# A change to a kernel

A Trainium2 kernel in raw Bass. Each change is traced through the code before it is run; then its result is given, and at the end why.

## The inputs

From the reference program:

~~~python
kernel_name = 'mk_adaln_d2_jaxref_r4_0eeb25'
~~~

The reference program's inputs, by name, type and shape:

~~~text
L0_attn_x: float32 [16, 1024, 256]
L0_attn_W_ret: float32 [256, 256]
L0_attn_b_ret: float32 [256]
L0_attn_ln1_scale: float32 [256]
L0_attn_ln1_bias: float32 [256]
L0_attn_W1: float32 [256, 1024]
L0_attn_b1: float32 [1024]
L0_attn_W2: float32 [1024, 256]
L0_attn_b2: float32 [256]
L0_attn_ln2_scale: float32 [256]
L0_attn_ln2_bias: float32 [256]
L0_ffn_norm_weight: float32 [256]
L0_ffn_router_weight: float32 [16, 256]
L0_ffn_router_bias: float32 [16]
L0_ffn_fc1_weight: float32 [16, 1024, 256]
L0_ffn_fc1_bias: float32 [16, 1024]
L0_ffn_fc2_weight: float32 [16, 256, 1024]
L0_ffn_fc2_bias: float32 [16, 256]
L0_c: float32 [16, 256]
L0_wmod: float32 [256, 1536]
L1_attn_W_pe: float32 [16, 62]
L1_attn_b_pe: float32 [62]
L1_attn_stt_energy: float32 [1, 16, 1, 31]
L1_attn_W_fc: float32 [256, 256]
L1_attn_gamma: float32 [256]
L1_attn_beta: float32 [256]
L1_ffn_W1: float32 [256, 1024]
L1_ffn_b1: float32 [1024]
L1_ffn_W2: float32 [1024, 256]
L1_ffn_b2: float32 [256]
L1_c: float32 [16, 256]
L1_wmod: float32 [256, 1536]
~~~

## The kernel

This version passes the check below. Parts that the changes do not touch are left out, as marked.

~~~python
from contextlib import ExitStack
from dataclasses import dataclass
import concourse.bass as bass
from concourse import mybir
F32 = mybir.dt.float32
F32R = mybir.dt.float32r
BF16 = mybir.dt.bfloat16
I32 = mybir.dt.int32
U32 = mybir.dt.uint32
ALU = mybir.AluOpType
ACT = mybir.ActivationFunctionType
AX_X = mybir.AxisListType.X
P = 128
BANK = 512
TOP_FIRST, TOP_ROUNDS, BIAS_ROUND = 4, 16, 22
EXTRA = {TOP_FIRST + TOP_ROUNDS - 1: ["gate_top"], BIAS_ROUND + 3: ["fc2_bias"]}
RANKS = [f"ranks{n}" for n in range(4)]
SETUP = {
    "tensor": ["mod_product0", "cols_turned0"] + [f"mod_product{n}" for n in range(1, 6)] + ["cols_turned1"] + [f"logits_turned{n}" for n in range(4)]
    + [f"counted_all{n}" for n in range(1, 33)] + ["ties_summed", "rows_summed"] + [f"taken_turned{n}" for n in range(4)],
    "scalar": ["c_tanh0", "c_tanh1", "mlp_high0", "mlp_high1"] + [f"logits_copied{n}" for n in range(4)] + ["gate_exp"] + [f"l1_mlp_high{n}" for n in range(4)],
    "vector": ["router_zero", "minus_half", "c_silu0", "c_silu1", "mod_copied0", "field0", "cols0", "ret_bias"]
    + [f"mod_copied{n}" for n in range(1, 6)] + ["mlp_low0", "field1", "rows0", "bias", "mlp_low1", "cols1", "rows1"]
    + [event for n in range(1, 33) for event in (f"counted{n}", *EXTRA.get(n, ()), f"kept{n}")] + ["compared", "row_totals", *RANKS, "ends"]
    + [f"taken{n}" for n in range(4)] + [f"shares{n}" for n in range(4)] + ["token_share"] + ["rows_split"] + [f"l1_mlp_low{n}" for n in range(4)],
    "pool": ["ident_zero", "ident", "zeros", "bias_zero", "gate_energy", "bias_rows_zero", "exponents", "pads0", "pads1", "windows", "bands"],
}
class Count:
    def __init__(self):
        self.n = 0
    def up(self, by=1):
        self.n += by
        return by
class Banks:
    def __init__(self):
        self.free = {}
    def take(self, pe, bank, sem, value):
        if bank in self.free:
            pe.wait_ge(*self.free[bank])
        self.free[bank] = (sem, value)
# ... lines 41 to 52 left out
def inverse_root(v, step, c, scratch, variance, eps):
    x, half, t, y = (scratch[:, i, :] for i in range(4))
    v.tensor_scalar(x, variance, eps, None, ALU.add)
    v.tensor_scalar(half, variance, -0.5, -0.5 * eps, ALU.mult, ALU.add).then_inc(step, c.up())
# ... lines 57 to 69 left out
def statistics(v, step, c, stats, moments, source, n, eps, scratch):
    for i in range(n):
        v.bn_stats(stats[:, i, :], source(i)).then_inc(step, c.up())
    v.wait_ge(step, c.n)
    for i in range(n):
        v.bn_aggr(moments[:, i, :], stats[:, i, :]).then_inc(step, c.up())
    v.wait_ge(step, c.n)
    return inverse_root(v, step, c, scratch, moments[:, 0:n, 1], eps)
def turn_columns(pe, bank, n, source, ident, sem, rows=P):
    for i in range(n):
        t = pe.transpose(bank[:, i * rows:(i + 1) * rows], source(i), ident[0:rows, 0:rows])
    t.then_inc(sem, 1)
class Kernel:
    def __init__(self, nc, A, out, ctx):
        self.nc, self.A, self.out, self.ctx = nc, A, out, ctx
        self.names, self.sems = {}, {}
        self.dve_step, self.stage_end = self.sem("dve_step"), self.sem("stage_end")
# ... lines 87 to 94 left out
        self.TT = 96
        self.NT = -(-self.S // self.TT)
        self.BAND = self.TT * self.HEADS * P
        assert self.D == 2 * P and self.S == 1024 and self.CAP == 1024 and self.E == 16
        self.psum = ctx.enter_context(nc.psum_tensor("bank", [P, 8 * BANK], F32))
        self.banks = [self.psum[:, i * BANK:(i + 1) * BANK] for i in range(8)]
        self.free = Banks()
    def sem(self, name):
        if name not in self.sems:
            self.sems[name] = self.ctx.enter_context(self.nc.semaphore(name))
        return self.sems[name]
    def setup(self, engine, event):
        return self.sem(f"{engine}_setup"), SETUP[engine].index(event) + 1
    def dram(self, name, shape):
        return self.nc.dram_tensor(name, shape, F32, kind="Internal").ap()
    def tile(self, ctx, name, shape, dt=F32):
        self.names[name] = self.names.get(name, 0) + 1
        if self.names[name] > 1:
            name = f"{name}_v{self.names[name]}"
        return ctx.enter_context(self.nc.sbuf_tensor(name, shape, dt))
    def ring(self, ctx, name, n, shape, dt=F32):
        return [self.tile(ctx, f"{name}{i}", shape, dt) for i in range(n)]
    def split_tile(self, ctx, name, shape):
        return Split(self.tile(ctx, name + "_high", shape, F32R), self.tile(ctx, name + "_low", shape, F32R))
    def split_ring(self, ctx, name, n, shape):
        return [self.split_tile(ctx, f"{name}{i}", shape) for i in range(n)]
# ... lines 121 to 141 left out
def product_of_conditions(K, t0, pe, n):
    s, bank = K.sem, MOD_BANKS[n]
# ... lines 144 to 148 left out
def copy_product(K, t0, v, n):
    s = K.sem
# ... lines 151 to 154 left out
def turn_fields(K, t0, pe, l):
    s = K.sem
# ... lines 157 to 161 left out
def copy_columns(K, v, l):
    s = K.sem
    first, width = (0, 4) if l == 0 else (4, 8)
    v.wait_ge(*K.setup("tensor", f"cols_turned{l}"))
    v.tensor_copy(K.cols[:, first:first + width, :].rearrange("p n b -> p (n b)"), K.banks[7][:, 0:width * K.B]).then_inc(s("vector_setup"), 1)
def silu(K, t0, v, c, l):
    s, step = K.sem, K.dve_step
# ... lines 169 to 173 left out
    step = K.dve_step
# ... lines 175 to 186 left out
def make_rows(K, t0, v, c, n):
    s = K.sem
# ... lines 189 to 192 left out
        v.tensor_tensor(rows[:, 0, :], field(K, t0, 0, 2), t0.vec[:, 0, :], ALU.mult)
        v.tensor_tensor(rows[:, 1, :], field(K, t0, 0, 2), t0.vec[:, 1, :], ALU.mult)
        v.tensor_copy(rows[:, 2, :], field(K, t0, 0, 4))
        v.tensor_copy(rows[:, 3, :], field(K, t0, 0, 3)).then_inc(s("vector_setup"), 1)
    else:
        v.tensor_copy(rows[:, 0, :], field(K, t0, 0, 5))
        v.tensor_tensor(rows[:, 1, :], field(K, t0, 1, 2), t0.vec[:, 2, :], ALU.mult)
        v.tensor_tensor(rows[:, 2, :], field(K, t0, 1, 2), t0.vec[:, 3, :], ALU.mult)
        v.tensor_copy(rows[:, 3, :], field(K, t0, 1, 5)).then_inc(s("vector_setup"), 1)
PLACES_B = {
# ... lines 203 to 209 stand in the diff
          (31.6, "take_mlp", 1), (32.3, "columns_one"), (35.3, "gain", 0, 5), (37.3, "gain", 1, 2), (39.3, "gain", 1, 5), (39.35, "rows", 1)]
def order_b(KF):
    plan = []
    def at(place, name, *args):
        plan.append((place % KF, len(plan), name, int(place // KF), args))
    for f in range(KF):
        at(EXPAND_B + f, "expand", f)
        at(PLACES_B["contract"] + f, "contract", f)
    for name, place in PLACES_B.items():
        if name == "contract":
# ... lines 220 to 228 left out
BANKS_B = {"modulate": (2, 0.6), "norm_mid": (2, 3.0), "affine_mid": (2, 0.6), "retain": (1, 0.5), "turn_out": (2, 0.6), "route": (1, 0.5), "expand": (1, 2.2)}
# ... lines 230 to 243 left out
def retention_tiles(K, ctx):
# ... lines 245 to 247 left out
    t.C, t.N, t.PER = t.GT // P, K.T // t.GT, K.S // t.GT
    C, GT = t.C, t.GT
    t.w1, t.w2 = K.split_tile(ctx, "w1", [P, KD, K.F]), K.split_tile(ctx, "w2", [P, KF, D])
    t.w_ret, t.w_router = K.tile(ctx, "w_ret", [P, KD, D]), K.tile(ctx, "w_router", [P, KD, P // C])
    t.ret_bias, t.ln1_scale, t.ln1_bias, t.b1 = (K.tile(ctx, n, [P, k]) for n, k in (("ret_bias", KD), ("ln1_scale", KD), ("ln1_bias", KD), ("b1", KF)))
    t.router_bias = K.tile(ctx, "router_bias", [P, 1])
    t.b2_full, t.b2, t.ones = K.tile(ctx, "b2_full", [P, 2, D]), K.tile(ctx, "b2", [P, 2, D], F32R), K.tile(ctx, "ones", [P, P], F32R)
    t.pick = K.tile(ctx, "b2_pick", [P, 2])
    t.nw_row = K.tile(ctx, "nw_row", [P, D])
    t.half, t.zeros, t.minus_half = K.tile(ctx, "half", [P, 1]), K.tile(ctx, "zeros", [P, K.BAND // P]), K.tile(ctx, "minus_half", [P, C])
    t.x, t.rows = K.ring(ctx, "x", 6, [P, C, D]), K.ring(ctx, "rows_v", 2, [P, 4, D])
    t.xh, t.h1T, t.th = K.tile(ctx, "xh", [P, C, D]), K.tile(ctx, "h1T", [P, KD, GT]), K.tile(ctx, "th", [P, KD, GT])
    t.q, t.r = K.ring(ctx, "q", 2, [P, KD, GT]), K.tile(ctx, "r", [P, KD, GT])
    t.xh2, t.h_full = K.tile(ctx, "xh2_", [P, C, D]), K.ring(ctx, "h_full", 2, [P, GT])
    t.hT = K.split_ring(ctx, "hT", 2, [P, KD, GT])
    t.stats = K.tile(ctx, "stats", [P, C, 6])
    kinds = ("in", "mid", "out", "x1", "rms")
    t.moments = {n: K.tile(ctx, f"moments_{n}", [P, C, 2]) for n in kinds}
    t.var, t.root = ({n: K.tile(ctx, f"{what}_{n}", [P, C]) for n in kinds} for what in ("var", "root"))
    t.less_mean, t.center = ({n: K.tile(ctx, f"{what}_{n}", [P, C]) for n in ("in", "mid")} for what in ("less_mean", "center"))
    t.sumsq = K.ring(ctx, "sumsq", 2, [P, C])
    placed = order_b(KF)
    t.steps, t.bank = [step for _, *step in placed], timed_banks(t.N, placed, KF, BANKS_B, range(6))
    return t
def later_retention_tiles(K, ctx, t):
    C, D = t.C, K.D
    t.gT = K.split_tile(ctx, "gT", [P, SLICES, t.GT])
    t.x1, t.h2, t.xn = (K.ring(ctx, n, 2, [P, C, D]) for n in ("x1_", "h2_", "xn"))
    t.xnT = K.tile(ctx, "xnT", [P, C, D])
    t.square, t.lg = K.tile(ctx, "square", [P, D]), K.ring(ctx, "lg", 2, [P, P])
def retention_sync(K, t, t0, e):
    s, A = K.sem, K.A
# ... lines 280 to 290 left out
    e.dma_start(t0.cT[1][:, :, :], A["L1_cT"].rearrange("(k p) b -> p k b", p=P)).then_inc(s("cond1"), 16)
    e.wait_ge(*K.setup("vector", "router_zero"))
    for dst, src in ((t.w_ret[:, :, :], A["L0_attn_W_ret"].rearrange("(k p) n -> p k n", p=P)),
# ... lines 294 to 299 left out
        e.dma_start(dst, src).then_inc(s("b_weights"), 16)
    e.dma_start(t0.wm[0][:, :, BANK:], wm[0][:, :, BANK:]).then_inc(s("cond_more"), 16)
    e.dma_start(t0.wm[1][:, :, :], wm[1]).then_inc(s("cond_more"), 16)
# ... lines 303 to 309 left out
    for name, i, *args in ordered(t.N, t.steps):
        if name == "load":
            if i >= 6:
                e.wait_ge(s("x1"), i - 5)
# ... lines 314 to 331 left out
        elif name == "residual":
            e.wait_ge(s("x1"), i + 1)
            e.dma_start(x1_dram[i], t.x1[i % 2][:, :, :]).then_inc(s(f"x1_sent{i % 2}"), 16)
        elif name == "turn_out":
            e.wait_ge(s("xn"), i + 1)
            e.dma_start(xn_dram[i], t.xn[i % 2][:, :, :]).then_inc(s(f"xn_sent{i % 2}"), 16)
        elif name == "route":
# ... lines 339 to 342 left out
    for n in range(2):
        for name, parts in (("x1_sent", 1), ("xn_sent", 1), ("lg_sent", t.C)):
            e.wait_ge(s(f"{name}{n}"), 16 * parts * (t.N // 2))
    e.wait_ge(s("zeros_sent"), 16 * (t.N + 2 * K.NT))
    e.wait_ge(s("rows_sent"), 32)
def retention_pool(K, t, t0, e):
    s, D, C = K.sem, K.D, t.C
    e.memset(K.ident[:, :], 0.0).then_inc(s("pool_setup"), 1)
    e.memset(K.zero[:, :], 0.0)
    e.wait_ge(*K.setup("pool", "ident_zero"))
# ... lines 353 to 366 stand in the diff
        b = i // t.PER
        if name == "root_in":
            root_and_center("in", "xh", i)
        elif name == "root_mid":
            root_and_center("mid", "xh2", i)
        elif name == "root_out":
            root("out", "var_out", i)
# ... lines 374 to 380 stand in the diff
                e.wait_ge(s("hT_high"), n + 1)
                e.tensor_tensor(t.hT[i % 2].low[:, k, :], t.h_full[n % 2][:, :], t.hT[i % 2].high[:, k, :], ALU.subtract).then_inc(s("hT_low"), 1)
        elif name == "add_row":
            e.wait_ge(s(f"rows_in{b % 2}"), 16 * (b // 2 + 1))
            e.wait_ge(s("xh"), i + 1)
            e.tensor_tensor(t.x[i % 6][:, :, :], t.x[i % 6][:, :, :], t.rows[b % 2][:, 1:2, :].to_broadcast([P, C, D]), ALU.add).then_inc(s("xr"), 1)
def retention_scalar(K, t, t0, e):
    s, D, C, KD, KF = K.sem, K.D, t.C, K.KD, K.KF
    for l, loaded in enumerate((32, 16)):
        e.wait_ge(s(f"cond{l}"), loaded)
        e.activation(t0.th[l][:, :, :], t0.cT[l][:, :, :], ACT.Tanh, scale=0.5).then_inc(s("scalar_setup"), 1)
    for name, i, *args in ordered(t.N, t.steps):
# ... lines 393 to 397 left out
        elif name in ("norm_in", "norm_mid_end"):
            kind, out, turned = ("in", t.xh, "xh_turned") if name == "norm_in" else ("mid", t.xh2, "xh2_turned")
            e.wait_ge(s(f"center_{kind}"), i + 1)
            if i >= 1:
                e.wait_ge(s(turned), 2 * i)
            for n in range(C):
                source = t.x[i % 6][:, n, :] if kind == "in" else mid_chunk(K, t, i, n)
                m = e.activation(out[:, n, :], source, ACT.Identity, scale=t.root[kind][:, n:n + 1], bias=t.center[kind][:, n:n + 1])
            m.then_inc(s("xh" if kind == "in" else "xh2"), 1)
# ... lines 407 to 442 left out
            bank = K.banks[t.bank["expand", i, f, 0]]
            e.wait_ge(s("g_product"), KF * i + f + 1)
            e.activation(bank[:, :], bank[:, :], ACT.Gelu_apprx_tanh, bias=t.b1[:, f:f + 1]).then_inc(s("g_full"), 1)
            for g in ([f - 1] if f else []) + ([f] if f == KF - 1 else []):
                m = KF * i + g
                e.wait_ge(s("g_full"), m + 1)
                if m >= SLICES:
                    e.wait_ge(s("v_part"), m - SLICES + 1)
                e.copy(t.gT.high[:, g % SLICES, :], K.banks[t.bank["expand", i, g, 0]][:, :]).then_inc(s("gT_high"), 1)
# ... lines 452 to 458 stand in the diff
                e.activation(t.square[:, :], t.h2[i % 2][:, c, :], ACT.Square, scale=D ** -0.5,
                             accum_out=t.sumsq[i % 2][:, c:c + 1]).then_inc(s("sumsq"), 1)
        elif name == "turn_out":
            if i >= 1:
                e.wait_ge(s("lg_product"), i)
            for k in range(KD):
                e.wait_ge(s("xn_turned"), 2 * i + k + 1)
                e.copy(t.xnT[:, k * 2:k * 2 + 2, :].rearrange("p a d -> p (a d)"), K.banks[t.bank["turn_out", i, k]][:, :]).then_inc(s("xnT"), 1)
        elif name == "route":
            e.wait_ge(s("lg_product"), i + 1)
            if i >= 2:
                e.wait_ge(s(f"lg_sent{i % 2}"), 16 * C * (i // 2))
# ... lines 471 to 486 stand in the diff
    v.memset(t.b2_full[:, :, :], 0.0)
    v.memset(t.w_router[:, :, :], 0.0).then_inc(s("vector_setup"), 1)
    v.memset(t.minus_half[:, :], -0.5).then_inc(s("vector_setup"), 1)
    v.memset(t.half[:, :], 0.5).then_inc(step, c.up())
    v.wait_ge(step, c.n)
    v.wait_ge(*K.setup("pool", "ident"))
    v.tensor_scalar(t.ones[:, :], K.ident[:, :], 0.0, 1.0, ALU.mult, ALU.add)
    for l in range(2):
        silu(K, t0, v, c, l)
# ... lines 496 to 500 left out
    def out_chunk(n):
        return K.banks[6 + n // 2][:, (n % 2) * D:(n % 2 + 1) * D]
    for name, i, *args in ordered(t.N, t.steps):
# ... lines 504 to 522 left out
            v.tensor_tensor(parts.low[:, :, :], t0.full[n][:, :, :], parts.high[:, :, :], ALU.subtract).then_inc(s("vector_setup"), 1)
        elif name == "bias" and i == 0:
            v.tensor_copy(t.b2[:, :, :], t.b2_full[:, :, :]).then_inc(step, c.up())
            v.wait_ge(step, c.n)
            v.tensor_scalar(t.b2_full[:, :, :], t.b2_full[:, :, :], t.pick[:, 0:1], None, ALU.mult).then_inc(step, c.up())
            v.wait_ge(step, c.n)
            v.scalar_tensor_tensor(out=t.b2[:, :, :], in0=t.b2[:, :, :], scalar=t.pick[:, 1:2], in1=t.b2_full[:, :, :],
                                   op0=ALU.mult, op1=ALU.add).then_inc(s("vector_setup"), 1)
        elif name == "stats_in":
            v.wait_ge(s(f"x_in{i % 2}"), 16 * (i // 2 + 1))
# ... lines 533 to 539 stand in the diff
            v.wait_ge(s("th"), 2 * i + k + 1)
            v.tensor_tensor_scan(t.q[i % 2][:, k, :], t.half[:, 0:1].to_broadcast([P, GT]), t.th[:, k, :], start,
                                 ALU.mult, ALU.add).then_inc(s("q"), 1)
            v.wait_ge(s("q"), 2 * i + k + 1)
            if i >= 1:
                v.wait_ge(s("r_turned"), i)
            v.wait_ge(s("h1T"), 2 * i + k + 1)
            v.scalar_tensor_tensor(out=t.r[:, k, :], in0=t.q[i % 2][:, k, :], scalar=0.25, in1=t.h1T[:, k, :],
                                   op0=ALU.mult, op1=ALU.add).then_inc(s("r"), 1)
        elif name == "stats_mid":
# ... lines 550 to 557 stand in the diff
                m = K.KF * i + g
                v.wait_ge(s("gT_high"), m + 1)
                v.tensor_tensor(t.gT.low[:, g % SLICES, :], K.banks[t.bank["expand", i, g, 0]][:, :], t.gT.high[:, g % SLICES, :],
# ... lines 561 to 569 stand in the diff
                m = v.scalar_tensor_tensor(out=t.x1[i % 2][:, n, :], in0=out_chunk(n), scalar=t.moments["out"][:, n, 0:1], in1=row[:, 0, :],
                                           op0=ALU.subtract, op1=ALU.mult)
            m.then_inc(s("centered"), 1)
        elif name == "residual":
            v.wait_ge(s("root_out"), i + 1)
            v.wait_ge(s("xr"), i + 1)
            v.wait_ge(s("centered"), i + 1)
            for n in range(C):
                m = v.scalar_tensor_tensor(out=t.x1[i % 2][:, n, :], in0=t.x1[i % 2][:, n, :], scalar=t.root["out"][:, n:n + 1], in1=t.x[i % 6][:, n, :],
                                           op0=ALU.mult, op1=ALU.add)
            m.then_inc(s("x1"), 1)
# ... lines 581 to 587 stand in the diff
                m = v.scalar_tensor_tensor(out=t.h2[i % 2][:, n, :], in0=t.x1[i % 2][:, n, :], scalar=t.moments["x1"][:, n, 0:1], in1=row[:, 2, :],
                                           op0=ALU.subtract, op1=ALU.mult).then_inc(step, c.up())
            v.wait_ge(step, c.n)
            for n in range(C):
# ... lines 592 to 600 stand in the diff
                v.wait_ge(s("xn_turned"), 2 * (i - 1))
                v.wait_ge(s(f"xn_sent{i % 2}"), 16 * (i // 2))
            for n in range(C):
                m = v.scalar_tensor_tensor(out=t.xn[i % 2][:, n, :], in0=t.h2[i % 2][:, n, :], scalar=t.root["rms"][:, n:n + 1],
                                           in1=t.nw_row[:, :], op0=ALU.mult, op1=ALU.mult)
            m.then_inc(s("xn"), 1)
def retention_tensor(K, t, t0, pe):
    s, D, C, KD, KF = K.sem, K.D, t.C, K.KD, K.KF
    def take(bank, signal, value):
        K.free.take(pe, bank, s(signal), value)
# ... lines 611 to 619 left out
    for name, i, *args in ordered(t.N, t.steps):
        if name == "mod_products" and i == 0:
            pe.wait_ge(*K.setup("vector", "c_silu1"))
            pe.wait_ge(s("cond1"), 16)
            pe.wait_ge(s("cond_more"), 32)
# ... lines 625 to 685 left out
        elif name == "turn_out":
            pe.wait_ge(s("xn"), i + 1)
            for k in range(KD):
                bank = take(t.bank["turn_out", i, k], "xnT", 2 * i + k + 1)
                turn_columns(pe, bank, C, lambda n: t.xn[i % 2][:, n, k * P:(k + 1) * P], K.ident, s("xn_turned"))
        elif name == "route":
            pe.wait_ge(s("xnT"), 2 * i + 2)
            bank = take(t.bank["route", i, 0], "lg", i + 1)
# ... lines 694 to 737 left out
    t.C = t.HT // P
    t.NI = 2 * E
    G, W, CH, HT, C = t.G, t.W, t.CH, t.HT, t.C
# ... lines 741 to 771 left out
def expert_sync(K, t, e):
    s, A, E = K.sem, K.A, K.E
    e.dma_start(t.L[:, :], K.logit_dram.rearrange("e (g t) -> (e g) t", g=t.G)).then_inc(s("logits_in"), 16)
    e.wait_ge(*K.setup("pool", "bias_zero"))
    for dst, src in ((t.block_ones[:, :], A["block_ones"]), (t.block_below[:, :], A["block_below"]), (t.positions[:, :], A["positions"]),
# ... lines 777 to 779 left out
        e.dma_start(dst, src).then_inc(s("routing_in"), 16)
# ... lines 781 to 798 left out
def expert_pool(K, t, e):
    s, C, KD, KF = K.sem, t.C, K.KD, K.KF
# ... lines 801 to 818 left out
    for name, i, *args in ordered(t.NI, t.steps):
# ... lines 820 to 839 left out
        elif name == "scatter":
            if x >= 1:
                for before in (2 * x - 2, 2 * x - 1):
                    e.wait_ge(s(f"added{before % 2}"), 64 * (before // 2 + 1))
# ... lines 844 to 850 left out
def expert_scalar(K, t, e):
    s, D, C, KD, KF = K.sem, K.D, t.C, K.KD, K.KF
# ... lines 853 to 923 left out
def expert_vector(K, t, v, c):
    s, step = K.sem, K.dve_step
    E, C, CH, G, W = K.E, t.C, t.CH, t.G, t.W
# ... lines 927 to 1068 left out
def expert_tensor(K, t, pe):
    s, D, E, C, KD, KF, CH = K.sem, K.D, K.E, t.C, K.KD, K.KF, t.CH
    def take(bank, signal, value):
        K.free.take(pe, bank, s(signal) if isinstance(signal, str) else signal, value)
# ... lines 1073 to 1170 left out
        elif name not in PARTS_D:
# ... lines 1172 to 1176 left out
def layer_one_tiles(K, ctx):
    t = Tiles()
    S, D, KD, H, KW, TT = K.S, K.D, K.KD, K.HEADS, K.KW, K.TT
    F = K.A["L1_ffn_W1"].shape[1]
    t.F, t.KF = F, F // P
    t.C = S // P
    t.HC = t.C // 2
# ... lines 1184 to 1189 left out
    C, HC, KF, PAD = t.C, t.HC, t.KF, t.PAD
# ... lines 1191 to 1197 left out
    t.minus_half = K.tile(ctx, "l1_minus_half", [P, HC])
    t.b1, t.per_count = K.tile(ctx, "l1_b1", [P, KF]), K.tile(ctx, "per_count", [P, S])
    t.x2, t.moe, t.v = (K.ring(ctx, n, k, [P, HC, D]) for n, k in (("x2_", 7), ("moe", 2), ("l1_v", 2)))
    t.h4T, t.h_full = K.split_ring(ctx, "h4T", 2, [P, KD, BANK]), K.tile(ctx, "l1_h_full", [P, KD, BANK])
    t.hidden = K.split_tile(ctx, "l1_hidden", [P, SLICES_D, BANK])
    t.row_in, t.row_gain, t.row_bias, t.row_out = (K.tile(ctx, n, [P, D]) for n in ("row_in", "row_gain", "row_bias", "row_out"))
    t.h3T, t.avgT = K.ring(ctx, "h3T", 2, [P, KD, S]), K.ring(ctx, "avgT", 2, [P, KD, PAD + S + PAD])
    t.convT = K.tile(ctx, "convT", [P, KD, t.CIRCLE])
    t.th, t.e, t.w = K.ring(ctx, "l1_th", 2, [P, 2, KD * t.RW]), K.ring(ctx, "energies", 2, [P, H, KW]), K.ring(ctx, "w", 2, [P, KW, H])
    t.top, t.total = K.ring(ctx, "top", 2, [P, H]), K.ring(ctx, "total", 2, [P, H])
    t.bandT = K.ring(ctx, "bandT", 2, [P, TT, H])
    t.window = K.ring(ctx, "window", 2, [P, H // 2, 2, 2 * t.HD])
    t.o = K.tile(ctx, "o", [P, HC, D])
    t.pe_full = t.e[0][:, :, :].rearrange("o (a j q) k -> o a j q k", j=KD, a=2)
    t.out_full = t.o[:, 0:2, :]
    t.stats = K.tile(ctx, "l1_stats", [P, HC, 6])
    kinds = ("in", "mid", "x3")
    t.moments = {n: K.tile(ctx, f"l1_moments_{n}", [P, HC, 2]) for n in kinds}
    t.var, t.root = ({n: K.tile(ctx, f"l1_{what}_{n}", [P, HC]) for n in kinds} for what in ("var", "root"))
    t.less_mean, t.center = ({n: K.tile(ctx, f"l1_{what}_{n}", [P, HC]) for n in ("in", "x3")} for what in ("less_mean", "center"))
    t.loads = 16 * 10
    placed = order_d(KF)
    t.steps, t.bank = [step for _, *step in placed], timed_banks(K.B, placed, 2 * KF, BANKS_D, range(6), ("kernel_product",))
    t.pieces, t.w_count, sent = {}, {}, [0, 0]
    for c in range(C):
        t.pieces[c], at = [], c * P
        while at < (c + 1) * P:
            rows = min(TT - at % TT, (c + 1) * P - at)
            t.pieces[c].append((at // TT, at % TT, rows, at - c * P))
# ... lines 1227 to 1232 left out
def layer_one_sync(K, t, e):
    s, A = K.sem, K.A
    B, D, H, KW, TT, NT = K.B, K.D, K.HEADS, K.KW, K.TT, K.NT
    C, HC = t.C, t.HC
    x1_dram = K.x1_dram.rearrange("(b c p) d -> b p c d", c=C, p=P)
    moe_dram = K.moe_dram.rearrange("(b c p) d -> b p c d", c=C, p=P)
    out_dram = K.out.rearrange("b (h c p) d -> b h p c d", c=HC, p=P)
# ... lines 1240 to 1246 left out
    def load_half(b, half):
        n = 2 * b + half
        cs = slice(half * HC, (half + 1) * HC)
# ... lines 1250 to 1256 left out
            e.wait_ge(s(f"out_sent{(n - 7) % 2}"), 16 * ((n - 7) // 2 + 1))
        if n >= 2:
            e.wait_ge(s(f"l1_x{n % 2}"), 16 * (n // 2))
        e.dma_start(t.x2[n % 7][:, :, :], x1_dram[b][:, cs, :]).then_inc(s(f"l1_x{n % 2}"), 16)
        if n >= 2:
            e.wait_ge(s("h3_turned"), 2 * (n - 1))
        e.dma_start(t.moe[n % 2][:, :, :], moe_dram[b][:, cs, :]).then_inc(s(f"l1_moe{n % 2}"), 16)
    for half in range(2):
        load_half(0, half)
    e.wait_ge(*K.setup("pool", "bias_rows_zero"))
    for dst, src in loads:
        e.dma_start(dst, src).then_inc(s("d_weights"), 16)
    for n, (_, src, width) in enumerate(mlp_quarters(K, t)):
        e.dma_start(mlp_full(t, n, width), src).then_inc(s(f"l1_mlp{n}"), 16)
    def load_band(n):
        b, i = divmod(n, NT)
        if b == B:
            return
        if n >= 2:
            e.wait_ge(s("conv_product"), n - 1)
        for c in range(i * TT // P, min(C - 1, (i * TT + TT - 1) // P) + 1):
            e.wait_ge(s(f"w_sent{(b * C + c) % 2}"), t.w_count[b * C + c])
        image = K.band_dram[b % 2][i].rearrange("(s t h) -> s t h", s=P, t=TT)
        for t0, t1, s0, s1 in t.parts:
            e.dma_start(t.bandT[n % 2][s0:s1, t0:t1, :], image[s0:s1, t0:t1, :]).then_inc(s(f"band_in{n % 2}"), 16)
    for name, b, *args in ordered(B, t.steps):
        if name == "load":
# ... lines 1284 to 1315 left out
        elif name == "result":
# ... lines 1317 to 1319 left out
            e.dma_start(out_dram[b, half], t.x2[n % 7][:, :, :]).then_inc(s(f"out_sent{half}"), 16)
    for half in range(2):
        e.wait_ge(s(f"out_sent{half}"), 16 * B)
def mlp_quarters(K, t):
    w1_rows, w2_rows = (K.A[n].rearrange("(k p) n -> p k n", p=P) for n in ("L1_ffn_W1", "L1_ffn_W2"))
    quarters = [(t.w1[:, k:k + 1, :], w1_rows[:, k:k + 1, :], t.F) for k in range(K.KD)]
    return quarters + [(t.w2[:, k:k + t.KF // 2, :], w2_rows[:, k:k + t.KF // 2, :], K.D) for k in (0, t.KF // 2)]
def mlp_full(t, n, width):
    return t.x2[n + 3][:, :, :].rearrange("p c d -> p (c d)").rearrange("p (k n) -> p k n", n=width)
def layer_one_pool(K, t, e):
    s, D, HC, KF = K.sem, K.D, t.HC, t.KF
    e.memset(t.pe_full, 0.0)
# ... lines 1332 to 1344 stand in the diff
        if name == "join":
            (half,) = args
            n = 2 * b + half
            e.wait_ge(s("shared"), n + 1)
            e.wait_ge(s("row_in"), 16 * (b + 1))
            e.tensor_tensor(t.moe[n % 2][:, :, :], t.moe[n % 2][:, :, :], t.row_in[:, :].unsqueeze(1).to_broadcast([P, HC, D]), ALU.mult).then_inc(s("gained"), 1)
        elif name == "add_row":
            (half,) = args
            n = 2 * b + half
            x2 = t.x2[n % 7]
            e.wait_ge(s("l1_xh"), n + 1)
            e.wait_ge(s("row_bias"), 16 * (b + 1))
            e.tensor_tensor(x2[:, :, :], x2[:, :, :], t.row_bias[:, :].unsqueeze(1).to_broadcast([P, HC, D]), ALU.add).then_inc(s("x2r"), 1)
        elif name == "root_in":
            root_and_center("in", "l1_xh", 2 * b + args[0])
        elif name == "root_mid":
            root("mid", 2 * b + args[0])
        elif name == "root_x3":
            root_and_center("x3", "h4", 2 * b + args[0])
# ... lines 1364 to 1376 left out
def layer_one_scalar(K, t, e):
    s, D, KD, C, HC, KF, TT, NT, H = K.sem, K.D, K.KD, t.C, t.HC, t.KF, K.TT, K.NT, K.HEADS
    quarters = mlp_quarters(K, t)
    for name, b, *args in ordered(K.B, t.steps):
        if name == "share":
            n = 2 * b + args[0]
            e.wait_ge(s(f"l1_moe{n % 2}"), 16 * (n // 2 + 1))
            for k in range(HC):
                m = e.activation(t.moe[n % 2][:, k, :], t.moe[n % 2][:, k, :], ACT.Copy, scale=K.token_share[:, HC * n + k:HC * n + k + 1])
            m.then_inc(s("shared"), 1)
        elif name in ("norm_in", "norm_x3"):
            n = 2 * b + args[0]
            kind, out, done = ("in", t.moe[n % 2], "l1_xh") if name == "norm_in" else ("x3", t.v[n % 2], "h4")
            e.wait_ge(s(f"l1_center_{kind}"), n + 1)
            for k in range(HC):
                m = e.activation(out[:, k, :], t.x2[n % 7][:, k, :], ACT.Identity, scale=t.root[kind][:, k:k + 1], bias=t.center[kind][:, k:k + 1])
# ... lines 1393 to 1401 left out
                             scale=K.cols[:, SCALE1A + k, b:b + 1], bias=K.cols[:, SHIFT1A + k, b:b + 1]).then_inc(s("h3T"), 1)
        elif name == "kernel_product":
            (ch,) = args
            n = b * C + ch
            if n == 0:
                e.wait_ge(s("d_weights"), t.loads)
                e.wait_ge(*K.setup("vector", "rows_split"))
            e.wait_ge(s("kernel_product"), n + 1)
            if n >= 2:
                e.wait_ge(s("gated_energy"), n - 1)
            e.activation(t.th[n % 2][:, :, :], kernel_view(K, t, b, ch, 1), ACT.Tanh, scale=0.5).then_inc(s("gate"), 1)
        elif name == "take_mlp" and b == 0:
            (n,) = args
            e.wait_ge(s(f"l1_mlp{n}"), 16)
            e.copy(quarters[n][0].high, mlp_full(t, n, quarters[n][2])).then_inc(s("scalar_setup"), 1)
        elif name == "exponentials":
            n = b * C + args[0]
            e.wait_ge(s("energies"), n + 1)
            e.activation(t.e[n % 2][:, :, :], t.e[n % 2][:, :, :], ACT.Exp).then_inc(s("exp"), 1)
        elif name == "window_turn":
            n = b * NT + args[0]
            if n == 0:
                e.wait_ge(*K.setup("pool", "windows"))
            e.wait_ge(s("window_turned"), n + 1)
            if n >= 2:
                e.wait_ge(s("conv_product"), n - 1)
            all_of = t.window[n % 2][:, :, :, :]
            out = bass.AP(all_of.tensor, all_of.offset, [all_of.ap[0], [4 * t.HD, H // 2], [3 * t.HD, 2], [1, t.HD]])
            src = K.banks[t.bank["window_turn", b, *args, 0]][:, 0:D].rearrange("p (a e d) -> p a e d", e=2, d=t.HD)
            e.copy(out, src).then_inc(s("window"), 1)
        elif name == "convolve":
# ... lines 1433 to 1435 left out
            before = C * b + ((i - 4) * TT + TT - 1) // P + 1 if i >= 4 else C * b
            if before:
                e.wait_ge(s("mixed"), before)
# ... lines 1439 to 1472 left out
def layer_one_vector(K, t, v, c):
    s, step = K.sem, K.dve_step
    D, KD, H, KW, S, C, HC, KF, PAD, NT = K.D, K.KD, K.HEADS, K.KW, K.S, t.C, t.HC, t.KF, t.PAD, K.NT
# ... lines 1476 to 1492 left out
    for name, b, *args in ordered(K.B, t.steps):
        if name == "add_in":
            n = 2 * b + args[0]
            x2 = t.x2[n % 7]
            v.wait_ge(s("gained"), n + 1)
            v.wait_ge(s(f"l1_x{n % 2}"), 16 * (n // 2 + 1))
            v.tensor_tensor(x2[:, :, :], x2[:, :, :], t.moe[n % 2][:, :, :], ALU.add).then_inc(s("x_in"), 1)
        elif name == "stats_in":
            n = 2 * b + args[0]
            x2 = t.x2[n % 7]
# ... lines 1503 to 1509 stand in the diff
            (n,) = args
            parts, _, width = quarters[n]
            v.wait_ge(*K.setup("scalar", f"l1_mlp_high{n}"))
            v.tensor_tensor(parts.low, mlp_full(t, n, width), parts.high, ALU.subtract).then_inc(s("vector_setup"), 1)
        elif name == "average":
            (k,) = args
            view = t.avgT[b % 2][:, k, PAD:PAD + S]
            v.wait_ge(s("h3T"), 4 * (b + 1))
            if b >= 2:
# ... lines 1519 to 1540 left out
            v.tensor_reduce(total[:, :], t.e[n % 2][:, :, :], AX_X, ALU.add).then_inc(step, c.up())
            v.wait_ge(step, c.n)
            v.reciprocal(total[:, :], total[:, :]).then_inc(step, c.up())
            v.wait_ge(step, c.n)
            if n >= 2:
                v.wait_ge(s(f"w_sent{n % 2}"), t.w_count[n - 2])
            v.tensor_tensor(t.w[n % 2][:, :, :].rearrange("p k h -> p h k"), t.e[n % 2][:, :, :],
                            total[:, :].unsqueeze(2).to_broadcast([P, H, KW]), ALU.mult).then_inc(s("w"), 1)
        elif name == "center_mid":
            (ch,) = args
            n, m, k = 2 * b + ch // HC, C * b + ch, ch % HC
            v.wait_ge(s("mixed"), m + 1)
# ... lines 1553 to 1567 stand in the diff
            v.wait_ge(s("l1_u"), HC * (n + 1))
            v.wait_ge(s("x2r"), n + 1)
            for k in range(HC):
                m = v.scalar_tensor_tensor(out=t.x2[n % 7][:, k, :], in0=t.v[n % 2][:, k, :], scalar=t.root["mid"][:, k:k + 1], in1=t.x2[n % 7][:, k, :],
                                           op0=ALU.mult, op1=ALU.add)
            m.then_inc(s("x3"), 1)
        elif name == "stats_x3":
            n = 2 * b + args[0]
# ... lines 1576 to 1583 stand in the diff
                v.wait_ge(s("h4T_high"), KD * n + k + 1)
                v.tensor_tensor(t.h4T[n % 2].low[:, k, :], t.h_full[:, k, :], t.h4T[n % 2].high[:, k, :], ALU.subtract).then_inc(s("h4T_low"), 1)
        elif name == "l1_low":
            half, f = args
            m = KF * (2 * b + half) + f
            v.wait_ge(s("l1_hidden_high"), m + 1)
            v.tensor_tensor(t.hidden.low[:, m % SLICES_D, :], K.banks[t.bank["l1_expand", b, half, f, 0]][:, :], t.hidden.high[:, m % SLICES_D, :],
                            ALU.subtract).then_inc(s("l1_hidden_low"), 1)
        elif name == "gain_out":
            n = 2 * b + args[0]
# ... lines 1594 to 1597 left out
            for pair in range(HC // 2):
# ... lines 1599 to 1601 left out
        elif name == "result":
            n = 2 * b + args[0]
            v.wait_ge(s("o_gain"), n + 1)
            v.tensor_tensor(t.x2[n % 7][:, :, :], t.x2[n % 7][:, :, :], t.o[:, :, :], ALU.add).then_inc(s("out"), 1)
def layer_one_tensor(K, t, pe):
    s, D, KD, H, KW, TT, NT, C, HC, KF, PAD = K.sem, K.D, K.KD, K.HEADS, K.KW, K.TT, K.NT, t.C, t.HC, t.KF, t.PAD
    def take(bank, signal, value):
        K.free.take(pe, bank, s(signal), value)
        return K.banks[bank]
    for name, b, *args in ordered(K.B, t.steps):
        if name == "turn_in":
# ... lines 1613 to 1615 left out
            for k in range(KD):
                bank = take(t.bank["turn_in", b, half, k], "h3T", 2 * n + k + 1)
                turn_columns(pe, bank, HC, lambda m: t.moe[n % 2][:, m, k * P:(k + 1) * P], K.ident, s("h3_turned"))
# ... lines 1619 to 1665 left out
        elif name == "turn_mid":
# ... lines 1667 to 1669 left out
            for k in range(KD):
                bank = take(t.bank["turn_mid", b, half, k], "l1_h_full", KD * n + k + 1)
                turn_columns(pe, bank, HC, lambda m: t.v[n % 2][:, m, k * P:(k + 1) * P], K.ident, s("h4_turned"))
# ... lines 1673 to 1683 left out
        elif name == "l1_contract":
# ... lines 1685 to 1692 left out
            for ch in range(HC):
# ... lines 1694 to 1697 left out
def build(nc, A, out):
    with ExitStack() as ctx:
        K = Kernel(nc, A, out, ctx)
        K.x1_dram, K.moe_dram = (K.dram(n, [K.T, K.D]) for n in ("x_after_retention", "moe_output"))
        K.xn_dram, K.logit_dram = K.dram("moe_input_and_gates", [K.T, K.D + K.E]), K.dram("router_logits", [K.E, K.T])
        K.rank_dram = K.dram("ranks", [K.E * K.T // P, P])
        K.row0_dram, K.row1_dram = K.dram("rows_layer0", [K.B, 4 * K.D]), K.dram("rows_layer1", [K.B, 4 * K.D])
        K.band_dram = [K.dram(f"bands{i}", [K.NT, K.BAND]) for i in range(2)]
        K.ident, K.cols, K.zero = K.tile(ctx, "ident", [P, P]), K.tile(ctx, "mod_columns", [P, 12, K.B]), K.tile(ctx, "zero", [P, 1])
        K.token_share = K.tile(ctx, "token_share", [P, K.T // P])
# ... lines 1708 to 1730 left out
        def vector(e):
            c = Count()
# ... lines 1733 to 1760 left out
def kernel(**inputs):
# ... lines 1762 to 1765 left out
    B, S, D = x["L0_attn_x"].shape
# ... lines 1767 to 1801 left out
    feed, A = {}, {}
    for name, a in arrays.items():
        a = np.ascontiguousarray(a)
        feed[f"in_{name}"] = a
        A[name] = nc.dram_tensor(f"in_{name}", a.shape, mybir.dt.from_np(a.dtype), kind="ExternalInput").ap()
    out = nc.dram_tensor("out", (B, S, D), F32, kind="ExternalOutput").ap()
# ... lines 1808 to 1810 left out
~~~

## The check

Each version is built for the chip and then run in the instruction-level simulator with its race detector on. The run must end, and the outputs must be finite and agree with the reference within bounds. A version can fail by a data race, a semaphore race, a deadlock, NaN or inf, wrong values, a read of memory that it has not written, or a refusal by the build. The simulator fills memory that was never written with NaN and refuses most reads of bytes that still belong to an earlier tile.

## Change 1, to the kernel above

~~~diff
--- before.py
+++ after.py
@@ -203,7 +203,7 @@
     "contract": 34.66, "load": 0.0, "stats_in": 7.06, "root_in": 11.0, "norm_in": 11.14, "modulate": 15.65, "retain": (18.02, 20.05),
     "run": (21.25, 21.93), "norm_mid": 27.18, "stats_mid": 28.59, "root_mid": 28.13, "norm_mid_end": 29.08, "affine_mid": 30.58, "load_rows": 31.05,
     "stats_out": 41.12, "root_out": 40.89, "center_out": 41.24, "add_row": 40.24, "residual": 41.55, "stats_x1": 41.92, "root_x1": 41.88,
-    "modulate_out": 43.81, "squares": 44.07, "rms": 45.06, "root_rms": 46.83, "rms_norm": 47.54, "turn_out": 49.8, "route": 50.0,
+    "modulate_out": 43.81, "squares": 44.07, "root_rms": 46.83, "rms_norm": 47.54, "turn_out": 49.8, "route": 50.0,
 }
 EXPAND_B = 32.0
 ONCE_B = [(20.6, "mod_products"), (22.0, "mod_copies"), (22.3, "take_mlp", 0), (30.9, "fields"), (30.95, "gain", 0, 2), (31.0, "rows", 0), (31.1, "bias"),
@@ -353,14 +353,20 @@
     e.affine_select(out=K.ident[:, :], in_=K.ident[:, :], compare_op=ALU.not_equal, fill=1.0, base=0,
                     pattern=[[-1, P]], channel_multiplier=1).then_inc(s("pool_setup"), 1)
     e.memset(t.zeros[:, :], 0.0).then_inc(s("pool_setup"), 1)
-    e.wait_ge(*K.setup("vector", "minus_half"))
+    taken_so_far = Count()
     def root(kind, signal, i):
-        e.wait_ge(s(signal), i + 1)
-        e.tensor_tensor(t.root[kind][:, :], t.var[kind][:, :], t.minus_half[:, :], ALU.pow).then_inc(s(f"root_{kind}"), 1)
+        e.wait_ge(s(signal), i + 1 if kind != "rms" else C * (i + 1))
+        if i == 0:
+            e.wait_ge(*K.setup("vector", "minus_half"))
+        source = t.sumsq[i % 2][:, :] if kind == "rms" else t.moments[kind][:, :, 1]
+        e.scalar_tensor_tensor(out=t.root[kind][:, :], in0=source, scalar=1e-5, in1=t.minus_half[:, :], op0=ALU.add, op1=ALU.pow).then_inc(s(f"root_{kind}"), 1)
     def root_and_center(kind, taken, i):
         if i >= 1:
             e.wait_ge(s(taken), i)
         root(kind, f"var_{kind}", i)
+        e.tensor_scalar(t.less_mean[kind][:, :], t.moments[kind][:, :, 0], -1.0, None, ALU.mult).then_inc(s("less_mean"), 1)
+        taken_so_far.up()
+        e.wait_ge(s("less_mean"), taken_so_far.n)
         e.wait_ge(s(f"root_{kind}"), i + 1)
         e.tensor_tensor(t.center[kind][:, :], t.less_mean[kind][:, :], t.root[kind][:, :], ALU.mult).then_inc(s(f"center_{kind}"), 1)
     for name, i, *args in ordered(t.N, t.steps):
@@ -374,7 +380,7 @@
         elif name == "root_x1":
             root("x1", "var_x1", i)
         elif name == "root_rms":
-            root("rms", "var_rms", i)
+            root("rms", "sumsq", i)
         elif name == "affine_mid":
             for k in range(K.KD):
                 n = K.KD * i + k
@@ -452,7 +458,7 @@
         elif name == "squares":
             e.wait_ge(s("h2"), i + 1)
             if i >= 2:
-                e.wait_ge(s("var_rms"), i - 1)
+                e.wait_ge(s("root_rms"), i - 1)
             for c in range(C):
                 if i or c:
                     e.wait_ge(s("sumsq"), C * i + c)
@@ -471,16 +477,13 @@
             e.activation(t.lg[i % 2][:, :], K.banks[t.bank["route", i, 0]][:, 0:P], ACT.Identity, bias=t.router_bias[:, 0:1]).then_inc(s("lg"), 1)
 def mid_chunk(K, t, i, n):
     return K.banks[t.bank["norm_mid", i, n // 2]][:, (n % 2) * K.D:(n % 2 + 1) * K.D]
-def moments(v, step, c, stats, moments, var, source, n, eps, signal, less_mean=None):
+def moments(v, step, c, stats, moments, source, n, signal):
     for i in range(n):
         v.bn_stats(stats[:, i, :], source(i)).then_inc(step, c.up())
     v.wait_ge(step, c.n)
     for i in range(n):
-        v.bn_aggr(moments[:, i, :], stats[:, i, :]).then_inc(step, c.up())
-    v.wait_ge(step, c.n)
-    if less_mean is not None:
-        v.tensor_scalar(less_mean, moments[:, 0:n, 0], -1.0, None, ALU.mult)
-    v.tensor_scalar(var, moments[:, 0:n, 1], eps, None, ALU.add).then_inc(signal, 1)
+        m = v.bn_aggr(moments[:, i, :], stats[:, i, :])
+    m.then_inc(signal, 1)
 def retention_vector(K, t, t0, v, c):
     s, step, D, C, KD, GT = K.sem, K.dve_step, K.D, t.C, K.KD, t.GT
     v.memset(t.router_bias[:, :], 0.0)
@@ -533,7 +536,7 @@
             if i >= 1:
                 v.wait_ge(s("center_in"), i)
             x = t.x[i % 6]
-            moments(v, step, c, t.stats, t.moments["in"], t.var["in"][:, :], lambda n: x[:, n, :], C, 1e-5, s("var_in"), t.less_mean["in"][:, :])
+            moments(v, step, c, t.stats, t.moments["in"], lambda n: x[:, n, :], C, s("var_in"))
         elif name == "run":
             (k,) = args
             start = -2.0 if i % t.PER == 0 else t.q[(i - 1) % 2][:, k, GT - 1:GT]
@@ -550,8 +553,7 @@
             v.wait_ge(s("r_turned"), i + 1)
             if i >= 1:
                 v.wait_ge(s("center_mid"), i)
-            moments(v, step, c, t.stats, t.moments["mid"], t.var["mid"][:, :], lambda n: mid_chunk(K, t, i, n), C, 1e-5, s("var_mid"),
-                    t.less_mean["mid"][:, :])
+            moments(v, step, c, t.stats, t.moments["mid"], lambda n: mid_chunk(K, t, i, n), C, s("var_mid"))
         elif name == "expand":
             (f,) = args
             for g in ([f - 1] if f else []) + ([f] if f == K.KF - 1 else []):
@@ -561,9 +563,10 @@
                                 ALU.subtract).then_inc(s("gT_low"), 1)
         elif name == "stats_out":
             v.wait_ge(s("v_part"), K.KF * (i + 1))
-            moments(v, step, c, t.stats, t.moments["out"], t.var["out"][:, :], out_chunk, C, 1e-5, s("var_out"))
+            moments(v, step, c, t.stats, t.moments["out"], out_chunk, C, s("var_out"))
         elif name == "center_out":
             v.wait_ge(s(f"rows_in{i // t.PER % 2}"), 16 * (i // t.PER // 2 + 1))
+            v.wait_ge(s("var_out"), i + 1)
             if i >= 2:
                 v.wait_ge(s(f"x1_sent{i % 2}"), 16 * (i // 2))
             for n in range(C):
@@ -581,7 +584,7 @@
         elif name == "stats_x1":
             x1 = t.x1[i % 2]
             v.wait_ge(s("x1"), i + 1)
-            moments(v, step, c, t.stats, t.moments["x1"], t.var["x1"][:, :], lambda n: x1[:, n, :], C, 1e-5, s("var_x1"))
+            moments(v, step, c, t.stats, t.moments["x1"], lambda n: x1[:, n, :], C, s("var_x1"))
         elif name == "modulate_out":
             v.wait_ge(s("root_x1"), i + 1)
             for n in range(C):
@@ -592,9 +595,6 @@
                 m = v.scalar_tensor_tensor(out=t.h2[i % 2][:, n, :], in0=t.h2[i % 2][:, n, :], scalar=t.root["x1"][:, n:n + 1], in1=row[:, 3, :],
                                            op0=ALU.mult, op1=ALU.add)
             m.then_inc(s("h2"), 1)
-        elif name == "rms":
-            v.wait_ge(s("sumsq"), C * (i + 1))
-            v.tensor_scalar(t.var["rms"][:, :], t.sumsq[i % 2][:, :], 1e-5, None, ALU.add).then_inc(s("var_rms"), 1)
         elif name == "rms_norm":
             v.wait_ge(s("root_rms"), i + 1)
             if i >= 2:
@@ -1332,13 +1332,18 @@
     e.memset(t.out_full, 0.0).then_inc(s("pool_setup"), 1)
     e.memset(t.minus_half[:, :], -0.5).then_inc(s("pool_setup"), 1)
     e.wait_ge(*K.setup("pool", "exponents"))
+    taken_so_far = Count()
     def root(kind, n):
-        e.wait_ge(s(f"l1_var_{kind}"), n + 1)
-        e.tensor_tensor(t.root[kind][:, :], t.var[kind][:, :], t.minus_half[:, :], ALU.pow).then_inc(s(f"l1_root_{kind}"), 1)
+        e.wait_ge(s(f"l1_var_{kind}"), (n + 1) * (HC if kind == "mid" else 1))
+        e.scalar_tensor_tensor(out=t.root[kind][:, :], in0=t.moments[kind][:, :, 1], scalar=1e-6 if kind == "mid" else 1e-5,
+                               in1=t.minus_half[:, :], op0=ALU.add, op1=ALU.pow).then_inc(s(f"l1_root_{kind}"), 1)
     def root_and_center(kind, taken, n):
         if n >= 1:
             e.wait_ge(s(taken), n)
         root(kind, n)
+        e.tensor_scalar(t.less_mean[kind][:, :], t.moments[kind][:, :, 0], -1.0, None, ALU.mult).then_inc(s("l1_less_mean"), 1)
+        taken_so_far.up()
+        e.wait_ge(s("l1_less_mean"), taken_so_far.n)
         e.wait_ge(s(f"l1_root_{kind}"), n + 1)
         e.tensor_tensor(t.center[kind][:, :], t.less_mean[kind][:, :], t.root[kind][:, :], ALU.mult).then_inc(s(f"l1_center_{kind}"), 1)
     for name, b, *args in ordered(K.B, t.steps):
@@ -1503,7 +1508,7 @@
             v.wait_ge(s("x_in"), n + 1)
             if n >= 1:
                 v.wait_ge(s("l1_center_in"), n)
-            moments(v, step, c, t.stats, t.moments["in"], t.var["in"][:, :], lambda k: x2[:, k, :], HC, 1e-5, s("l1_var_in"), t.less_mean["in"][:, :])
+            moments(v, step, c, t.stats, t.moments["in"], lambda k: x2[:, k, :], HC, s("l1_var_in"))
         elif name == "prepare" and b == 0:
             prepare()
         elif name == "take_mlp" and b == 0:
@@ -1553,15 +1558,13 @@
             source, mean = K.banks[t.bank["mix", b, ch, 0]][:, 0:D], t.moments["mid"][:, k, :]
             v.bn_stats(t.stats[:, k, :], source).then_inc(step, c.up())
             v.wait_ge(step, c.n)
-            v.bn_aggr(mean, t.stats[:, k, :]).then_inc(step, c.up())
-            v.wait_ge(step, c.n)
+            v.bn_aggr(mean, t.stats[:, k, :]).then_inc(s("l1_var_mid"), 1)
+            v.wait_ge(s("l1_var_mid"), HC * n + k + 1)
             v.wait_ge(s("row_gain"), 16 * (b + 1))
             if n >= 2:
                 v.wait_ge(s("h4_turned"), KD * (n - 1))
             v.scalar_tensor_tensor(out=t.v[n % 2][:, k, :], in0=source, scalar=mean[:, 0:1], in1=t.row_gain[:, :],
                                    op0=ALU.subtract, op1=ALU.mult).then_inc(s("l1_u"), 1)
-            if k == HC - 1:
-                v.tensor_scalar(t.var["mid"][:, :], t.moments["mid"][:, :, 1], 1e-6, None, ALU.add).then_inc(s("l1_var_mid"), 1)
         elif name == "residual_mid":
             n = 2 * b + args[0]
             v.wait_ge(s("l1_root_mid"), n + 1)
@@ -1576,8 +1579,7 @@
             v.wait_ge(s("x3"), n + 1)
             if n >= 1:
                 v.wait_ge(s("l1_center_x3"), n)
-            moments(v, step, c, t.stats, t.moments["x3"], t.var["x3"][:, :], lambda k: t.x2[n % 7][:, k, :], HC, 1e-5, s("l1_var_x3"),
-                    t.less_mean["x3"][:, :])
+            moments(v, step, c, t.stats, t.moments["x3"], lambda k: t.x2[n % 7][:, k, :], HC, s("l1_var_x3"))
         elif name == "turn_mid":
             n = 2 * b + args[0]
             for k in range(KD):
~~~

### Trace

1. Hunks in order.
 - `PLACES_B`: the step "rms" is dropped.
 - `retention_pool`: the `minus_half` wait moves into `root` at `i == 0`. `root` becomes one Pool `scalar_tensor_tensor` (add eps, then pow) that reads `moments[kind][:, :, 1]` or `sumsq`. Pool now writes `less_mean`, with a new semaphore `less_mean`.
 - `root_rms`: waits on `sumsq`.
 - `squares`: waits on `root_rms` instead of `var_rms`.
 - `moments`: the last `bn_aggr` raises the signal; the wait after it, `less_mean` and `var` go.
 - The retention calls follow; `center_out` gains a `var_out` wait; the vector "rms" branch goes.
 - Layer one: the same Pool change with `l1_less_mean`. `center_mid` raises `l1_var_mid` once per chunk, and the `var["mid"]` write goes. The calls for "in" and "x3" follow.

2. Is the new Pool operand set legal? `in0=t.moments[kind][:, :, 1]` is [P, C] with a step of 2, `minus_half` is [P, C], and `root` is [P, C]; in layer one all three are [P, HC]. All are fp32 SBUF tiles, and `sumsq` is an SBUF tile too, so Pool touches no PSUM. Pool already ran `ALU.pow` in the replaced line. The Trainium skill does not say whether Pool lacks the scalar-tensor-tensor form. No illegality is shown, and a small risk stays.

3. Does the arithmetic stay the same? Before: var = variance + 1e-5, then pow -0.5. Now: (variance + 1e-5) pow -0.5. In layer one "mid" keeps 1e-6 and the others 1e-5. The rms kind reads sums already scaled by `scale=D ** -0.5` and adds 1e-5 as before. `less_mean` is the mean times -1.0 as before. Values close.

4. Is `minus_half` ready? Every kind's first `root` call has i = 0 and waits for vector_setup >= 2, which is raised by `v.memset(t.minus_half[:, :], -0.5)`. Vector's later wait on Pool's "ident" comes after that memset, so there is no cycle. In layer one the memset of `minus_half` is itself the Pool event of `K.setup("pool", "exponents")`, which is waited.

5. Are the counts right? `taken_so_far` rises once per `root_and_center`, and only Pool raises `less_mean`: 1, 2, 3, and so on over both kinds, with the wait on that exact count. `root_in` is then awaited at i+1. No wait can be met by another increment. In layer one `l1_var_mid` is raised once per chunk. With HC = 4, n = 0 waits for 4 and n = 1 for 8. `center_mid` waits for HC*n+k+1, which is 1 at the first chunk and 4 at k = 3, its own `bn_aggr`. One semaphore net is added to an unprinted total.

6. Can Vector overwrite moments that Pool still reads in retention?
 - "in" and "mid": at tile i the branch waits `center_in` or `center_mid` >= i. The center instruction follows Pool's awaited reads of tile i-1. Closed.
 - "out": `residual` of i-1 waits root_out >= i. Its place 41.55 + KF(i-1) precedes 41.12 + KF*i.
 - "x1": `modulate_out` of i-1 (43.81) waits root_x1 >= i and precedes `stats_x1` of i when KF >= 2.
 All four close.

7. Does removing "rms" lose an order? Pool's write of `root["rms"]` for tile i must follow Vector's `rms_norm` of i-1. Pool waits sumsq >= C*(i+1), and the scalar squares wait h2 >= i+1, raised by `modulate_out` of i at 43.81 + KF*i. `rms_norm` of i-1 stands at 47.54 + KF(i-1), earlier for KF >= 4. Layer one's quarters, which must fill x2 slots of 4*256 elements, suggest F = 1024 and KF = 8; layer zero's `L0_attn_W1` is [256, 1024], so its KF is 8 too. For the `sumsq` ring, tile i = 2 waits root_rms >= 1, so tile 0's root is done before slot 0 is rewritten. Closed.

8. `center_out` reads `moments["out"]` on Vector, right after `bn_aggr`. The Trainium skill warns that the DRAIN does not make a same-engine read-after-write safe. The new `v.wait_ge(s("var_out"), i + 1)` closes it. `modulate_out` reads `moments["x1"]` after root_x1, which Pool raises only after var_x1. Closed.

9. `t.stats` is shared by all kinds, and the wait after `bn_aggr` is gone. Can the next `bn_stats` overwrite `stats` while `bn_aggr` reads it? With KF = 8 the round on Vector runs stats_out 1.12, stats_x1 1.92, stats_mid 4.59, stats_in 7.06. After stats_out, `center_out` waits var_out. After stats_x1, `modulate_out` waits root_x1. After stats_mid, `run` waits on its own later `q`. From stats_in to the next stats_out (7.06 to 1.12) the printed Vector waits are root_rms, gT_high and v_part, none shown to follow that `bn_aggr`. What remains is a read followed by a write on one engine. The Trainium skill calls the VectorE queue strict FIFO and says the next op does not start until the pipe empties, unless not held. Its measured hazards are read-after-write, not this. The later `bn_stats` also has `rms_norm` and a gT_low subtraction in front of it. No overtaking write is shown, yet a strict detector could object.

10. Pool's own hazards. `less_mean` of tile i+1 is written after var_in, which Vector raised after center_in >= i+1, so the earlier center read is complete. `root` and `center` keep their `taken` wait on the scalar engine. Pool works on the same partitions in every one of these instructions, so the caution about different cores does not bite. RAW of `less_mean` and `root` is awaited.

11. Layer one. "in" and "x3" wait `l1_center_in` or `l1_center_x3` >= n before `bn_aggr`, as in step 6. "mid" differs: Pool's root of n now reads all HC columns of `moments["mid"]`, and `center_mid` at n+1, k = 0 rewrites column 0. Before, Pool read `var["mid"]`, rewritten only at k = 3 of the next half. The order needed is `residual_mid` of n, which waits `l1_root_mid` >= n+1, ahead of the next half's first `center_mid`. The waits in `center_mid` (`mixed`, `row_gain`, `h4_turned` at KD*(n-1)) do not give it by themselves. The places of `order_d` are left out. In retention the residual stands 0.43 after the statistics, while eight chunks spread evenly over 2*KF = 16 places would be about 2 apart, so such spacing would put `residual_mid` first.

12. Weighing. No fault is certain on the printed lines. First by risk is `moments["mid"]` in layer one against Pool's new read, resting on an unprinted plan; next is the unawaited `stats` reuse. Both would be data races. The riskiest new access is Pool's read of moments. It closes in retention through `center_in`, `center_mid`, `residual` and `modulate_out`, and in layer one's "mid" most likely through `residual_mid`'s `v.wait_ge(s("l1_root_mid"), n + 1)`. The forecast is a pass, with a data race as the alternative.

Verdict before the run: it passes the check (chance of passing: 60 in 100).

### Result

The version was refused by the build.

~~~text
ValueError: I-44132: Engine Pool is invalid for TensorScalarPtr instruction. Must be DVE. A scalar_tensor_tensor runs only on the Vector engine (DVE), and the compiler refuses the program. Use nc.vector.scalar_tensor_tensor
  line 1742, in gpsimd: retention_pool(K, t1, t0, e)
  line 375, in retention_pool: root_and_center("in", "xh", i)
  line 366, in root_and_center: root(kind, f"var_{kind}", i)
  line 362, in root: e.scalar_tensor_tensor(out=t.root[kind][:, :], in0=source, scalar=1e-5, in1=t.minus_half[:, :], op0=ALU.add, op1=ALU.pow).then_inc(s(f"root_{kind}"), 1)
~~~

## Why change 1 failed

Another version passed the same check. Against the failing version (the hunks that bear on the fault; 13 others are left out):

~~~diff
--- before.py
+++ after.py
@@ -353,13 +357,16 @@
     e.affine_select(out=K.ident[:, :], in_=K.ident[:, :], compare_op=ALU.not_equal, fill=1.0, base=0,
                     pattern=[[-1, P]], channel_multiplier=1).then_inc(s("pool_setup"), 1)
     e.memset(t.zeros[:, :], 0.0).then_inc(s("pool_setup"), 1)
-    taken_so_far = Count()
+    taken_so_far, roots_so_far = Count(), Count()
     def root(kind, signal, i):
         e.wait_ge(s(signal), i + 1 if kind != "rms" else C * (i + 1))
         if i == 0:
             e.wait_ge(*K.setup("vector", "minus_half"))
         source = t.sumsq[i % 2][:, :] if kind == "rms" else t.moments[kind][:, :, 1]
-        e.scalar_tensor_tensor(out=t.root[kind][:, :], in0=source, scalar=1e-5, in1=t.minus_half[:, :], op0=ALU.add, op1=ALU.pow).then_inc(s(f"root_{kind}"), 1)
+        e.tensor_scalar(t.var[kind][:, :], source, 1e-5, None, ALU.add).then_inc(s("var_root"), 1)
+        roots_so_far.up()
+        e.wait_ge(s("var_root"), roots_so_far.n)
+        e.tensor_tensor(t.root[kind][:, :], t.var[kind][:, :], t.minus_half[:, :], ALU.pow).then_inc(s(f"root_{kind}"), 1)
     def root_and_center(kind, taken, i):
         if i >= 1:
             e.wait_ge(s(taken), i)
@@ -1508,7 +1517,7 @@
             v.wait_ge(s("x_in"), n + 1)
             if n >= 1:
                 v.wait_ge(s("l1_center_in"), n)
-            moments(v, step, c, t.stats, t.moments["in"], lambda k: x2[:, k, :], HC, s("l1_var_in"))
+            moments(v, step, c, t.stats["in"], t.moments["in"], lambda k: x2[:, k, :], HC, s("l1_var_in"))
         elif name == "prepare" and b == 0:
             prepare()
         elif name == "take_mlp" and b == 0:
~~~

The rule comes from the message: "A scalar_tensor_tensor runs only on the Vector engine (DVE)", reported as "Engine Pool is invalid for TensorScalarPtr instruction. Must be DVE." Change 1 fused the eps add and the power in `root` of `retention_pool` into `e.scalar_tensor_tensor(out=t.root[kind][:, :], in0=source, scalar=1e-5, in1=t.minus_half[:, :], op0=ALU.add, op1=ALU.pow)`. There `e` is the Pool engine, as the traceback's `in gpsimd: retention_pool(K, t1, t0, e)` shows. The first step to reach it is `root_and_center("in", "xh", i)`, and the build stops there. The same call in `layer_one_pool` would break the same rule; the build never got that far.

The passing version cures this. In `root` of `retention_pool` it replaces the call by `e.tensor_scalar(t.var[kind][:, :], ..., None, ALU.add)`, a wait on `var_root` at `roots_so_far.n`, and the old `e.tensor_tensor(..., ALU.pow)`; the hunk for `layer_one_pool` is not printed. Both of these operations build on Pool in that version. The kernel before the change kept the add on Vector and ran the power on Pool with `tensor_tensor`.

The `t.stats["in"]` tile in the other printed hunk plays no part in this refusal.

On a chip. The build refuses this version, so no program exists and nothing reaches a chip.

The trace in hindsight. Step 2 went wrong. It tested shapes, dtype and memory, then let `ALU.pow` in the replaced `tensor_tensor` stand for a different instruction, wrote "No illegality is shown, and a small risk stays", and step 12 dropped that risk. The printed code gave a hint, not proof: every printed `scalar_tensor_tensor` in the passing kernel is issued as `v.`, while the printed Pool arithmetic is `tensor_tensor`. The engine restriction is a rule of the build.

Step 5 counted one net new semaphore. The printed lines add `less_mean` and `l1_less_mean` and remove `var_rms`, which is one, so that holds.

Step 9 left the reuse of `t.stats` open as a second fault. Its list of printed Vector waits is also incomplete: `rms_norm`, at 7.54, waits on `xn_turned` and `xn_sent` too, though neither is shown to follow that `bn_aggr`. The printed hunk of the passing version uses `t.stats["in"]` in layer one; its retention lines for `stats` are not printed, and whether the checker would have objected to the reuse was not run. Whether the `moments["mid"]` read of step 11 stays in the passing version is not shown, because its layer-one `root` is not printed.

To carry over. When a change moves or fuses work onto another engine, check that this engine accepts that very instruction, not only its ALU operation and operands; `scalar_tensor_tensor` on Pool is refused by the build, which takes it only on Vector.
